# A change to a kernel

A Trainium2 kernel in raw Bass for eight cores. Each change is traced through the code before it is run; then its result is given, and at the end why.

## The inputs

From the reference program:

~~~python
kernel_name = 'mk_xattn_ffn_d4_seqx_r8_2d1d85'
~~~

The reference program's inputs, by name, type and shape, before any split over the cores:

~~~text
x: float32 [16, 64, 512]
ctx_4096: float32 [16, 64, 512]
mask_BxSxS2_ff0: float32 [16, 64, 64]
mask_1x1xSxS2_ff0: float32 [1, 1, 64, 64]
L0_xattn_Wq_w: float32 [512, 512]
L0_xattn_Wq_b: float32 [512]
L0_xattn_Wk_w: float32 [512, 512]
L0_xattn_Wk_b: float32 [512]
L0_xattn_fn_w: float32 [512]
L0_xattn_qn_w: float32 [512]
L0_xattn_kn_w: float32 [512]
L0_ffn_base_W: float32 [512, 512]
L0_ffn_gate_W: float32 [28, 512]
L0_ffn_lora_A: float32 [28, 8, 512]
L0_ffn_lora_B: float32 [28, 512, 8]
L1_xattn_wq: float32 [512, 4096]
L1_xattn_wk: float32 [512, 1024]
L1_xattn_wv: float32 [512, 1024]
L1_xattn_wo: float32 [4096, 512]
L1_ffn_weight_packed: int32 [8192, 16]
L1_ffn_weight_scale: float16 [8192, 1]
L1_ffn_weight_var_mask: bool [8192]
L1_ffn_bias: float32 [512]
L2_xattn_Wq: float32 [4096, 512]
L2_xattn_Wk: float32 [1024, 512]
L2_xattn_Wv: float32 [1024, 512]
L2_xattn_Wo: float32 [512, 4096]
L2_xattn_q_norm_w: float32 [128]
L2_xattn_k_norm_w: float32 [128]
L2_ffn_router_w: float32 [4, 512]
L2_ffn_A: float32 [4, 16, 512]
L2_ffn_B: float32 [4, 512, 16]
L3_xattn_Wq: float32 [512, 4096]
L3_xattn_Wk: float32 [512, 512]
L3_xattn_Wv: float32 [512, 512]
L3_xattn_Wo: float32 [4096, 512]
L3_ffn_W_base: float32 [512, 512]
L3_ffn_b_base: float32 [512]
L3_ffn_A_w: float32 [16, 512]
L3_ffn_B_w: float32 [512, 16]
L3_ffn_router_w: float32 [8, 512]
L3_ffn_cores: float32 [8, 16, 16]
~~~

## The kernel

This version passes the check below. Parts that the changes do not touch are left out, as marked.

~~~python
from contextlib import ExitStack
import concourse.bass as bass
import numpy as np
from concourse import mybir
F32 = mybir.dt.float32
F32R = mybir.dt.float32r
F16 = mybir.dt.float16
I32 = mybir.dt.int32
U32 = mybir.dt.uint32
U8 = mybir.dt.uint8
ALU = mybir.AluOpType
ACT = mybir.ActivationFunctionType
AX_X = mybir.AxisListType.X
P = 128
CORES = 8
B, S, D = 16, 64, 512
BPC = B // CORES
KC = D // P
HD = 128
HEADS = 32
GH = 4
GROUPS = HEADS // GH
NEG = -1.0e30
NKV = 8 * HD
C_BLK, C_COS, C_SIN, C_IOTA, C_END = 0, 128, 256, 384, 416
LAYERS = ("L1", "L2", "L3")
LAG_Q, LAG_S, LAG_P, LAG_O = 1, 2, 3, 4
STEPS = GROUPS + LAG_O
class Ffn:
    def __init__(self, name, phase, base, bias, experts, rank, mix, scale):
        self.name, self.phase, self.base, self.bias, self.experts, self.rank = name, phase, base, bias, experts, rank
        self.mix, self.scale = mix, scale
        self.wide = experts * rank
        self.chunks = 2 if self.wide > P else 1
        self.chunk = self.wide // self.chunks if self.chunks > 1 else P
        self.down = (rank if mix else self.wide) + experts
# ... lines 37 to 40 left out
FFNS = {f.name: f for f in (F0, F1, F2, F3)}
def layer_blocks(lay):
    out = []
    for i in range(STEPS):
        if i < GROUPS:
            out.append((lay, "q", i))
        if lay == "L3" and i == 0:
            out += [("L3", "k", "x"), ("L3", "v", "x")]
        if 0 <= i - LAG_O:
            out.append((lay, "o", i - LAG_O))
    return out
STREAM = [("L0", "q"), ("L0", "k"), ("L1", "k", 0), ("L1", "k", 1), ("L1", "v", 0), ("L1", "v", 1)]
# ... lines 53 to 55 left out
def weight_of(block):
    return block[:2] if block[0] == "L3" and block[1] != "q" and block[1] != "o" else block
WEIGHTS = list(dict.fromkeys(weight_of(b_) for b_ in STREAM if b_[0] != "F1"))
F1_BLOCK = STREAM.index(("F1", "base"))
RAW, SPLIT = 5, 4
AHEAD = 3
BLOCK = KC * D
DENSE = [b_ for b_ in STREAM if b_[1] in ("k", "q", "v")]
GATES = ["F0", "F2", "F3"]
for f_, before_ in (("F0", ("L2", "v", 0)), ("F2", ("L3", "k", "ctx")), ("F3", ("L3", "q", GROUPS - 1))):
    DENSE.insert(DENSE.index(before_) + 1, (f_, "gate"))
SPLIT_PHASES = [0, 1, 2, 3, 4, 6, 7]
GATE_PHASES = [FFNS[f_].phase for f_ in GATES]
TURNS = [("x", 0), ("L0", "q"), ("L0", "k"), ("L1", "k", 0), ("L1", "k", 1), ("x", 1), ("x", 2)]
# ... lines 70 to 72 left out
NORMED = [d_ for d_ in DENSE if d_[0] == "L2" and d_[1] in "kq"]
ROWS = [t_ for t_ in TURNS if t_[0] in ("L0", "L1", "L2", "L3")]
ROTATED = [t_ for t_ in ROWS if t_[0] == "L1"]
POOL_ADDS = [("L1", "k", 1)] + [("L1", "q", g_) for g_ in range(LAG_O, GROUPS)]
GROUP_USES = {lay_: [(lay_, g_) for g_ in range(GROUPS)] for lay_ in LAYERS}
SCORES = ["L0"] + GROUP_USES["L1"] + GROUP_USES["L2"] + GROUP_USES["L3"] + ["F3"]
PTURNS = ["L0", "F0"] + GROUP_USES["L1"] + GROUP_USES["L2"] + ["F2"] + GROUP_USES["L3"] + ["F3"]
TRANSPOSED = GROUP_USES["L1"] + GROUP_USES["L2"]
OUTS = GROUP_USES["L1"] + GROUP_USES["L2"] + GROUP_USES["L3"]
SUMS = ["L0", "F0", "L1", "F1", "L2", "F2", "L3", "F3"]
def build(nc, a, out):
    with ExitStack() as ctx:
        def sb(name, cols, dt=F32):
            return ctx.enter_context(nc.sbuf_tensor(name, [P, cols], dt))
        def sem(name):
            return ctx.enter_context(nc.semaphore(name))
        bank = [ctx.enter_context(nc.psum_tensor(f"bank{i}", [P, 512], F32)) for i in range(8)]
        dense_bank, turn_bank, score_bank, pt_bank, o_bank, sum_bank = bank[0:2], bank[2], bank[3], bank[4], bank[5:7], bank[7]
        x = sb("x", D)
        xn = sb("xn", D)
        xT, cT = [[sb(f"{n}_{p}", KC * P, F32R)[:, :].rearrange("p (c r) -> p c r", c=KC) for p in ("hi", "lo")] for n in ("xT", "cT")]
        raw = [sb(f"w_raw{i}", BLOCK) for i in range(RAW)]
        split = [[sb(f"w_{p}{i}", BLOCK, F32R) for p in ("hi", "lo")] for i in range(SPLIT)]
        l0_rows = sb("l0_rows", 2 * D)
        c_nat, feat = l0_rows[:, 0:D], l0_rows[:, D:2 * D]
        x32 = c_nat
        gate_w = sb("gate_w", KC * F0.down)
        identity, cst = sb("identity", P), sb("cst", C_END)
        bq_row, bk_row, fn_row = sb("bq_row", D), sb("bk_row", D), sb("fn_row", D)
        m1, m2 = sb("m1", 4 * S), sb("m2", 4 * S)
        up = {"F0": sb("up_F0", 2 * D), "F2": sb("up_F2", D), "F3": sb("up_F3", D)}
        cores = sb("cores", P)
        rows = [sb(f"rows{i}", D) for i in range(2)]
        rope_a, rope_b = sb("rope_a", D), sb("rope_b", D)
        squares = rope_b
        kT = [sb(f"kT{i}", NKV) for i in range(2)]
        v = [sb(f"v{i}", BPC * NKV) for i in range(2)]
        qT = [sb(f"qT{i}", GH * P) for i in range(2)]
        s_sb = sb("s_sb", 512)
        st_sb = sb("st_sb", 2 * P)
        probs = [sb(f"probs{i}", 512) for i in range(2)]
        pT = [sb(f"pT{i}", 512) for i in range(2)]
        oT = [[sb(f"oT_{p}{i}", GH * P, F32R)[:, :].rearrange("p (h r) -> p h r", h=GH) for p in ("hi", "lo")] for i in range(2)]
        hm = sb("hm", 2 * P)
        mT = sb("mT", P)
        packed, scale16, mask_words = sb("packed", 2 * D, I32), sb("scale16", 2 * D, F16), sb("mask_words", D // 2, I32)
        nib, scales = up["F0"][:, :].bitcast(I32), l0_rows[:, :]
        mask8 = mask_words[:, :].bitcast(U8)
        small = sb("small", 192)
        idx8 = sb("idx8", 8, U32)
        ident = identity[:, :]
# ... lines 124 to 150 left out
        o_full, o_hi, o_lo, wo_done = sem("o_full"), sem("o_hi"), sem("o_lo"), sem("wo_done")
# ... lines 152 to 158 left out
        zeroed, norm_ready = sem("zeroed"), sem("norm_ready")
        dve_step = sem("dve_step")
        def nth(uses, use):
            return uses.index(use) + 1
        def slot_loads(n):
            return len([m for m in range(n + 1) if m % RAW == n % RAW and m != F1_BLOCK])
        def at(*block_):
            return STREAM.index(block_)
        def summed(name):
            if name in LAYERS:
                return wo_done, nth(OUTS, (name, GROUPS - 1))
            return sum_full, nth([u for u in SUMS if u not in LAYERS], name)
        def used(n):
            block_ = STREAM[n]
            if block_[1] == "o":
                return wo_done, nth(OUTS, (block_[0], block_[2]))
            if block_[1] == "base":
                return summed(block_[0])
            return dense_full, nth(DENSE, block_)
        HALVES = [slice(0, BLOCK // 2), slice(BLOCK // 2, BLOCK)]
        def chunks(n):
            return [t[:, :].rearrange("p (c n) -> p c n", c=KC) for t in split[n % SPLIT]]
        def heads(ap):
            return ap.rearrange("p (h d) -> p h d", h=GH)
        def turned(ap):
            return ap.rearrange("p (c r) -> p c r", r=P)
        x_banks = (turn_bank, pt_bank)
        def l3_rows(of):
            return [(b if of == "x" else 1 - b, slice(b * S, (b + 1) * S)) for b in range(BPC)]
        START_TURNS = ("ctx", "feat")
        def split_with_q(lay, i):
            if lay != "L2":
                return [at(lay, "q", i) + AHEAD] if i < GROUPS else []
            if i == GROUPS:
                return [at(lay, "o", i - LAG_O) + AHEAD - 1]
            return [at(lay, "q", i) + AHEAD - 1] if 0 < i < GROUPS else []
        def split_with_o(lay, i):
            return [at(lay, "o", i - LAG_O) + AHEAD - (lay == "L2" and i < GROUPS)] if i >= LAG_O else []
        def last_group(lay):
            return lay, GROUPS - 1
        def phase_of(use):
            return SUMS.index(use if use in SUMS else use[0])
        def scored(use):
            return (st_full, nth(TRANSPOSED, use)) if use in TRANSPOSED else (s_full, nth(SCORES, use))
        block = ctx.enter_context(nc.Block())
        @block.sync
        def _(sp):
            sp.dma_start(x[:, :], a["x"]).then_inc(s_x, 16)
            sp.dma_start(c_nat, a["ctx"]).then_inc(s_ctx, 16)
            for n, name in enumerate(STREAM):
                if name == ("L0", "k"):
                    sp.dma_start(fn_row[:, :], a["fn"].partition_broadcast(P)).then_inc(s_fn, 16)
                if name == ("L1", "k", 1):
                    sp.dma_start(bq_row[:, :], a["bq"].partition_broadcast(P)).then_inc(s_row[0], 16)
                if name == ("L1", "v", 0):
                    sp.dma_start(bk_row[:, :], a["bk"].partition_broadcast(P)).then_inc(s_row[1], 16)
                    sp.dma_start(qk_raw, a["qkw"]).then_inc(s_row[1], 16)
                    sp.dma_start(cst[:, :], a["cst"]).then_inc(s_cst, 16)
                if name == ("F0", "base"):
                    sp.dma_start(gate_w[:, :], a["gF0"]).then_inc(s_gate, 16)
                    sp.dma_start(up["F0"][0:F0.chunk, :], a["upF0"]).then_inc(s_up0, 16)
                if name == ("L1", "q", 0):
                    sp.dma_start(m1[:, :], a["m1"]).then_inc(s_mask, 16)
                    sp.dma_start(m2[:, :], a["m2"]).then_inc(s_mask, 16)
                    sp.dma_start(norms, a["norms"]).then_inc(s_mask, 16)
                if name == ("L1", "q", 0):
                    sp.dma_start(packed[:, :], a["packed"]).then_inc(s_f1, 16)
                    sp.dma_start(scale16[:, :], a["scale16"]).then_inc(s_f1, 16)
                    sp.dma_start(mask_words[:, :], a["mask8"]).then_inc(s_f1, 16)
                if name == ("L1", "q", 5):
                    sp.dma_start(up["F2"][:, :], a["upF2"]).then_inc(s_up, 16)
                    sp.dma_start(up["F3"][:, :], a["upF3"]).then_inc(s_up, 16)
                    sp.dma_start(cores[:, :], a["cores"]).then_inc(s_up, 16)
                if name in (("L1", "q", 4), ("L3", "q", 4)):
                    f = F2 if name[0] == "L1" else F3
                    sp.wait_ge(dense_full, nth(DENSE, ((F0 if f is F2 else F2).name, "gate")))
                    sp.dma_start(gate_w[:, 0:KC * f.down], a["g" + f.name]).then_inc(s_gate, 16)
                if name == ("L1", "q", 4):
                    sp.wait_ge(x_added, nth(SUMS, "L0"))
                    sp.dma_start(bq_row[:, :], a["biasF1"].partition_broadcast(P)).then_inc(s_bias[0], 16)
                    sp.dma_start(bk_row[:, :], a["biasF3"].partition_broadcast(P)).then_inc(s_bias[1], 16)
                if n == F1_BLOCK:
                    continue
                if n >= RAW:
                    sp.wait_ge(w_lo, n - RAW + 1)
                sp.dma_start(raw[n % RAW][:, :], a["w"][WEIGHTS.index(weight_of(name))]).then_inc(raw_loaded[n % RAW], 16)
            sp.wait_ge(x_added, nth(SUMS, "F3"))
            sp.dma_start(out, x[:, :]).then_inc(s_out, 16)
            sp.wait_ge(s_out, 16)
        @block.gpsimd
        def _(pool):
            pool.memset(eps5, 1e-5)
            pool.memset(eps6, 1e-6).then_inc(eps_ready, 1)
            pool.memset(hm[:, :], 0.0)
            for area in v:
                ins = pool.memset(area[:, :], 0.0)
            ins.then_inc(zeroed, 1)
            rope_after = {at(*use) + AHEAD: [use] for use in POOL_ADDS if use[1] == "q"}
            rope_after[at("L1", "v", 1)] = [use for use in POOL_ADDS if use[1] == "k"]
            for n, name in enumerate(STREAM):
                for use in rope_after.get(n, []):
                    m = ROWS.index(use)
                    pool.wait_ge(rotated, nth(ROTATED, use))
                    pool.wait_ge(turn_full, nth(TURNS, ROWS[m - 2]))
                    nc.gpsimd.tensor_tensor(rows[m % 2][:, :], rope_a[:, :], rope_b[:, :], ALU.add).then_inc(rows_ready, 1)
                for f, after in ((F1, ("F1", "base")), (F3, ("F3", "base"))):
                    if name == after:
                        pool.wait_ge(xn_ready, f.phase + 1)
                        pool.wait_ge(s_bias[f is F3], 16)
                        row = bk_row if f is F3 else bq_row
                        nc.gpsimd.tensor_tensor(x[:, :], x[:, :], row[:, :], ALU.add).then_inc(bias_added, 1)
        @block.scalar
        def _(act):
            def high_half(n, j):
                if n >= len(STREAM):
                    return
                if n == F1_BLOCK:
                    act.wait_ge(f1_ready, 2 * j + 2)
                elif j == 0:
                    act.wait_ge(raw_loaded[n % RAW], 16 * slot_loads(n))
                if j == 0 and n >= SPLIT:
                    act.wait_ge(*used(n - SPLIT))
                half = HALVES[j]
                nc.scalar.activation(split[n % SPLIT][0][:, half], raw[n % RAW][:, half], ACT.Copy).then_inc(w_hi, 1)
            def high_w(n):
                high_half(n, 0)
                high_half(n, 1)
            steps = [0]
            def chain(ins):
                steps[0] += 1
                ins.then_inc(act_step, 1)
                act.wait_ge(act_step, steps[0])
            def root(dst, src, scale, eps, done):
                chain(nc.scalar.activation(dst, src, ACT.Ln, scale=scale, bias=eps))
                nc.scalar.activation(dst, dst, ACT.Exp, scale=-0.5).then_inc(done, 1)
            def norm_x(phase):
                act.wait_ge(var_x, phase + 1)
                root(rstd, mv[:, 1:2], 1.0, eps5, root_x)
            def norm_heads(use):
                act.wait_ge(var_heads, nth(NORMED, use))
                root(rn, ss, 1.0 / HD, eps5, root_heads)
            def high_turned(use, dst):
                n = START_TURNS.index(use)
                act.wait_ge(start_full, n + 1)
                nc.scalar.activation(dst, turned(o_bank[n][:, :]), ACT.Copy).then_inc(start_hi, 1)
            def by_half(area, j):
                return area[:, j * 2:j * 2 + 2, :]
            def x_turned(phase, j):
                if j == 0:
                    act.wait_ge(x_half, phase + 1)
                else:
                    act.wait_ge(turn_full, nth(TURNS, ("x", phase)))
                return turned(x_banks[j][:, 0:2 * P])
            def high_x(phase):
                for j in range(2):
                    src = x_turned(phase, j)
                    nc.scalar.activation(by_half(xT[0], j), src, ACT.Copy).then_inc(x_hi, 1)
            def plain_x(phase):
                for j in range(2):
                    src = x_turned(phase, j)
                    ins = nc.scalar.activation(by_half(turned(x32), j), src, ACT.Copy)
                    ins.then_inc(turn_free if phase == F2.phase and j else x_plain, 1)
            def copy_turned(use, dst, src, scale=1.0):
                act.wait_ge(turn_full, nth(TURNS, use))
                nc.scalar.activation(dst, src, ACT.Copy, scale=scale).then_inc(turn_free, 1)
            def turned_keys(lay, j):
                use = (lay, "k", j)
                src = heads(turn_bank[:, :])
                if lay != "L3":
                    if lay == "L2":
                        act.wait_ge(norm_ready, 1)
                    copy_turned(use, heads(kT[LAYERS.index(lay)][:, j * D:(j + 1) * D]), src, norm_w if lay == "L2" else 1.0)
                    return
                act.wait_ge(st_full, nth(TRANSPOSED, last_group("L1")))
                act.wait_ge(turn_full, nth(TURNS, use))
                dst = kT[0][:, :].rearrange("p (h b k) -> p h b k", h=4, b=BPC)
                for i, (b, place) in enumerate(l3_rows(j)):
                    ins = nc.scalar.activation(dst[:, :, b, place], src[:, :, i * S:(i + 1) * S], ACT.Copy)
                ins.then_inc(turn_free, 1)
            def values(lay, j):
                use = (lay, "v", j)
                n = DENSE.index(use)
                act.wait_ge(dense_full, n + 1)
                act.wait_ge(zeroed, 1)
                src = dense_bank[n % 2]
                if lay == "L3":
                    act.wait_ge(o_full, nth(OUTS, last_group("L1")))
                    for b, place in l3_rows(j):
                        ins = nc.scalar.activation(v[0][place, b * D:(b + 1) * D], src[place, :], ACT.Copy)
                else:
                    for b in range(BPC):
                        place = slice((1 - b) * S, (2 - b) * S)
                        ins = nc.scalar.activation(v[LAYERS.index(lay)][place, b * NKV + j * D:b * NKV + (j + 1) * D], src[place, :], ACT.Copy)
                ins.then_inc(dense_free[n % 2], 1)
            def square_heads(use):
                n = DENSE.index(use)
                act.wait_ge(dense_full, n + 1)
                act.wait_ge(rows_ready, ROWS.index(use))
                nc.scalar.activation(squares[:, :], dense_bank[n % 2][:, :], ACT.Square).then_inc(squared, 1)
            def exp_scores(use, width, scale, total=None):
                act.wait_ge(s_shift, nth(SCORES, use))
                sv = s_sb[:, 0:width]
                if total is None:
                    nc.scalar.activation(sv, sv, ACT.Exp, scale=scale).then_inc(s_exp, 1)
                else:
                    nc.scalar.activation(sv, sv, ACT.Exp, scale=scale, accum_out=total).then_inc(s_exp, 1)
            def copy_probs(use, width=512, rows_=P, scale=1.0):
                n = PTURNS.index(use)
                act.wait_ge(pt_full, n + 1)
                if n >= 2 and PTURNS[n - 2] in OUTS:
                    act.wait_ge(o_full, nth(OUTS, PTURNS[n - 2]))
                elif n >= 2:
                    act.wait_ge(*summed(PTURNS[n - 2]))
                nc.scalar.activation(pT[n % 2][0:rows_, 0:width], pt_bank[0:rows_, 0:width], ACT.Copy, scale=scale).then_inc(pt_ready, 1)
            def copy_scores_t(use):
                n = TRANSPOSED.index(use)
                act.wait_ge(st_full, n + 1)
                act.wait_ge(s_full, SCORES.index(use))
                nc.scalar.activation(st_sb[:, :], score_bank[:, 2 * P:4 * P], ACT.Copy).then_inc(st_ready, 1)
            def high_o(use):
                n = OUTS.index(use)
                act.wait_ge(o_full, n + 1)
                if n >= 2:
                    act.wait_ge(wo_done, n - 1)
                dst = oT[n % 2][0].rearrange("p h (b r) -> p b h r", b=BPC)
                nc.scalar.activation(dst, o_bank[n % 2][:, :].rearrange("p (b h r) -> p b h r", b=BPC, h=GH), ACT.Copy).then_inc(o_hi, 1)
            nc.scalar.preload_act_table_set("natural_log_exp_and_others")
            act.dma_start(ident, a["ident"]).then_inc(s_ident, 16)
            act.wait_ge(eps_ready, 1)
            norm_x(0)
            act.wait_ge(s_ctx, 16)
            nc.scalar.activation(squares[:, :], c_nat, ACT.Square, accum_out=feat_ss).then_inc(squared, 1)
            act.wait_ge(squared, 1)
            root(feat_r, feat_ss, 1.0 / D, eps6, root_l0)
            high_x(0)
            high_w(at("L0", "q"))
            high_turned("ctx", cT[0])
            high_turned("feat", oT[0][0])
            high_w(at("L0", "k"))
# ... lines 398 to 419 left out
            def ffn(f, between=None):
                act.wait_ge(gate_in, 2 + ("F0", "F2", "F3").index(f.name) + 1)
                if f.mix:
                    nc.scalar.activation(gates[:, 0:f.experts], gates[:, 0:f.experts], ACT.Exp, accum_out=gate_a).then_inc(gate_out, 1)
                else:
                    nc.scalar.activation(gate_e, gate_d, ACT.Exp).then_inc(gate_out, 1)
                if between:
                    between()
                copy_probs(f.name, f.chunks * P, f.chunk, 1.0 if f.mix else f.scale)
                if f.mix:
                    act.wait_ge(s_full, nth(SCORES, f.name))
                    nc.scalar.activation(mT[:, :], score_bank[:, 0:P], ACT.Copy, scale=f.scale).then_inc(mx_ready, 1)
            def copy_queries(use):
                n = OUTS.index(use)
                if n >= 2:
                    act.wait_ge(*scored(OUTS[n - 2]))
                copy_turned((use[0], "q", use[1]), qT[n % 2][:, :].rearrange("p (b h r) -> p h b r", b=BPC, h=GH),
                            turn_bank[:, :].rearrange("p (h b r) -> p h b r", h=GH, b=BPC))
# ... lines 438 to 522 left out
            def between():
                turned_keys("L3", "ctx")
                high_half(at("L3", "k", "x"), 0)
# ... lines 526 to 537 left out
        def _(dve):
            steps = [0]
            def mark(ins):
                steps[0] += 1
                ins.then_inc(dve_step, 1)
                return steps[0]
            def chain(ins):
                dve.wait_ge(dve_step, mark(ins))
            def low_w(n):
                if n >= len(STREAM):
                    return
                dve.wait_ge(w_hi, 2 * n + 2)
                hi, lo = split[n % SPLIT]
                nc.vector.tensor_tensor(lo[:, :], raw[n % RAW][:, :], hi[:, :].bitcast(F32), ALU.subtract).then_inc(w_lo, 1)
            def low_turned(use, hi, lo):
                n = START_TURNS.index(use)
                dve.wait_ge(start_hi, n + 1)
                nc.vector.tensor_tensor(lo, turned(o_bank[n][:, :]), hi.bitcast(F32), ALU.subtract).then_inc(start_lo, 1)
            def low_x(phase):
                for j in range(2):
                    dve.wait_ge(x_hi, 2 * SPLIT_PHASES.index(phase) + j + 1)
                    of = lambda area: area[:, 2 * j:2 * j + 2, :]
                    nc.vector.tensor_tensor(of(xT[1]), turned(x_banks[j][:, 0:2 * P]), of(xT[0]).bitcast(F32), ALU.subtract)\
                        .then_inc(turn_free if j else x_lo, 1)
            def layer_norm(phase, between=None):
                chain(nc.vector.bn_stats(stats, x[:, :]))
                nc.vector.bn_aggr(mv, stats).then_inc(var_x, 1)
                if between:
                    between()
                dve.wait_ge(root_x, phase + 1)
                if phase >= 1:
                    dve.wait_ge(turn_full, nth(TURNS, ("x", phase - 1)))
                nc.vector.tensor_scalar(xn[:, :], x[:, :], mv[:, 0:1], rstd, ALU.subtract, ALU.mult).then_inc(xn_ready, 1)
            def add_sum(name, biases=0):
                if biases:
                    dve.wait_ge(bias_added, biases)
                dve.wait_ge(*summed(name))
                nc.vector.tensor_tensor(x[:, :], sum_bank[:, :], x[:, :], ALU.add).then_inc(x_added, 1)
                dve.wait_ge(x_added, nth(SUMS, name))
            def rows_of(use):
                n = ROWS.index(use)
                if n >= 1:
                    dve.wait_ge(rows_ready, n)
                if n >= 2:
                    dve.wait_ge(turn_full, nth(TURNS, ROWS[n - 2]))
                return rows[n % 2][:, :]
            def rope(use):
# ... lines 585 to 594 left out
                nc.vector.tensor_tensor(tb[:, :, 0:h2], src[:, :, h2:HD], table(C_SIN, h2), ALU.mult)
                nc.vector.tensor_tensor(tb[:, :, h2:HD], src[:, :, 0:h2], table(C_SIN + h2, h2), ALU.mult).then_inc(rotated, 1)
                dve.wait_ge(rotated, nth(ROTATED, use))
                dve.sem_inc(dense_free[n % 2], 1)
                if use not in POOL_ADDS:
                    nc.vector.tensor_tensor(dst, rope_a[:, :], rope_b[:, :], ALU.add).then_inc(rows_ready, 1)
            def norm_heads(use):
                n = DENSE.index(use)
                dst = rows_of(use)
                dve.wait_ge(squared, 3 + nth(NORMED, use))
                nc.vector.tensor_reduce(ss, heads(squares[:, :]), AX_X, ALU.add).then_inc(var_heads, 1)
                dve.wait_ge(root_heads, nth(NORMED, use))
                nc.vector.tensor_tensor(heads(dst), heads(dense_bank[n % 2][:, :]), rn.unsqueeze(2).to_broadcast([P, GH, HD]), ALU.mult)\
                    .then_inc(rows_ready, 1)
                dve.wait_ge(rows_ready, nth(ROWS, use))
                dve.sem_inc(dense_free[n % 2], 1)
            def copy_rows(use):
                n = DENSE.index(use)
                dst = rows_of(use)
                dve.wait_ge(dense_full, n + 1)
                nc.vector.tensor_copy(dst, dense_bank[n % 2][:, :]).then_inc(rows_ready, 1)
                dve.wait_ge(rows_ready, nth(ROWS, use))
                dve.sem_inc(dense_free[n % 2], 1)
            def take_rows(use):
                {"L1": rope, "L2": norm_heads, "L3": copy_rows}[use[0]](use)
            def gates_top2(f, bank_):
# ... lines 621 to 627 left out
                chain(nc.vector.max(top8, logits))
                nc.vector.tensor_tensor(gate_d, top8[:, 1:2], top8[:, 0:1], ALU.subtract).then_inc(gate_in, 1)
                chain(nc.vector.max_index(idx8[:, :], top8, logits))
                chain(nc.vector.tensor_copy(idxf, idx8[:, 0:2]))
# ... lines 632 to 640 left out
            def gates_all(f, bank_):
                e, r = f.experts, f.rank
                chain(nc.vector.tensor_reduce(gate_d, bank_[:, r:r + e], AX_X, ALU.max))
                nc.vector.tensor_scalar(gates[:, 0:e], bank_[:, r:r + e], gate_d, None, ALU.subtract).then_inc(gate_in, 1)
                dve.wait_ge(gate_out, 3)
                chain(nc.vector.reciprocal(gate_r, gate_a))
                return bank_[:, 0:r].unsqueeze(1).to_broadcast([P, e, r])
            def middle(f):
                n = DENSE.index((f.name, "gate"))
                dve.wait_ge(dense_full, n + 1)
                dve.wait_ge(zeroed, 1)
                h = (gates_all if f.mix else gates_top2)(f, dense_bank[n % 2])
                e = f.experts
                nc.vector.scalar_tensor_tensor(out=hm[:, 0:f.wide].rearrange("p (e r) -> p e r", e=e), in0=h, scalar=gate_r,
                                               in1=gates[:, 0:e].unsqueeze(2).to_broadcast([P, e, f.rank]),
                                               op0=ALU.mult, op1=ALU.mult).then_inc(p_ready, 1)
                dve.wait_ge(p_ready, nth(PTURNS, f.name))
                dve.sem_inc(dense_free[n % 2], 1)
            def f1_nibbles(part):
                if part:
                    chain(nc.vector.tensor_scalar(packed[:, :], packed[:, :], 15, None, ALU.bitwise_and))
                else:
                    chain(nc.vector.tensor_scalar(nib, packed[:, :], 4, 15, ALU.logical_shift_right, ALU.bitwise_and))
            def f1_scales(part):
                if part:
                    chain(nc.vector.tensor_tensor(scales, scale16[:, :], scales, ALU.mult))
                else:
                    dve.wait_ge(s_f1, 3 * 16)
                    chain(nc.vector.tensor_scalar(scales, mask8, 0.5, 0.5, ALU.mult, ALU.add))
            def f1_weight(half):
                dve.wait_ge(w_lo, F1_BLOCK - RAW + 1)
                dst = raw[F1_BLOCK % RAW][:, HALVES[half]].rearrange("p (s n) -> p s n", s=2)
                of_half = slice(half * D, (half + 1) * D)
                for part, src in enumerate((packed[:, :], nib)):
                    nc.vector.scalar_tensor_tensor(out=dst[:, part, :], in0=src[:, of_half], scalar=-8.0, in1=scales[:, of_half],
                                                   op0=ALU.add, op1=ALU.mult).then_inc(f1_ready, 1)
# ... lines 677 to 687 left out
            def l0_rows_of(j):
                return rows[ROWS.index(("L0", j)) % 2][:, :]
            def add_bias(j, row):
                n = DENSE.index(("L0", j))
                dve.wait_ge(dense_full, n + 1)
                nc.vector.tensor_tensor(l0_rows_of(j), dense_bank[n % 2][:, :], row[:, :], ALU.add).then_inc(gate_in, 1)
                dve.wait_ge(gate_in, n + 1)
                dve.sem_inc(dense_free[n % 2], 1)
            def scale_rows(j):
                dve.wait_ge(root_l0, 2 + ("q", "k").index(j))
                nc.vector.tensor_scalar(l0_rows_of(j), l0_rows_of(j), r0[j], None, ALU.mult).then_inc(rows_ready, 1)
# ... lines 699 to 720 left out
            chain(nc.vector.tensor_reduce(mx[:, 0:1], sv, AX_X, ALU.max))
            nc.vector.tensor_scalar(sv, sv, mx[:, 0:1], None, ALU.subtract).then_inc(s_shift, 1)
            dve.wait_ge(s_exp, 1)
            chain(nc.vector.reciprocal(rc[:, 0:1], sm[:, 0:1]))
# ... lines 725 to 729 left out
            def attend(lay):
# ... lines 731 to 733 left out
                def shift_scores(use):
                    dve.wait_ge(p_ready, PTURNS.index(use))
                    dve.wait_ge(s_full, nth(SCORES, use))
                    src = score_bank[:, 0:4 * w].rearrange("p (j k) -> p j k", j=4)
                    if not wide:
                        m = m1 if lay == "L1" else m2
                        nc.vector.scalar_tensor_tensor(out=s_sb[:, 0:4 * w], in0=score_bank[:, 0:4 * w], scalar=float(HD) ** -0.5, in1=m[:, :],
                                                       op0=ALU.mult, op1=ALU.add).then_inc(s_free, 1)
                        dve.wait_ge(s_free, nth(SCORES, use))
                        src = sv
                    chain(nc.vector.tensor_reduce(mx, src, AX_X, ALU.max))
                    nc.vector.tensor_tensor(sv, src, mx.unsqueeze(2).to_broadcast([P, 4, w]), ALU.subtract).then_inc(s_shift, 1)
                def low_o(use):
                    n = OUTS.index(use)
                    dve.wait_ge(o_hi, n + 1)
                    hi, lo = [o.rearrange("p h (b r) -> p b h r", b=BPC) for o in oT[n % 2]]
                    nc.vector.tensor_tensor(lo, o_bank[n % 2][:, :].rearrange("p (b h r) -> p b h r", b=BPC, h=GH), hi.bitcast(F32),
                                            ALU.subtract).then_inc(o_lo, 1)
                def probabilities(use):
                    dve.wait_ge(s_exp, nth(SCORES, use))
                    chain(nc.vector.tensor_reduce(sm, sv, AX_X, ALU.add))
                    chain(nc.vector.reciprocal(rc, sm))
                    n = OUTS.index(use)
                    if n >= 2:
                        dve.wait_ge(pt_full, nth(PTURNS, OUTS[n - 2]))
                    dst = probs[n % 2][:, 0:4 * w].rearrange("p (j k) -> p j k", j=4)
                    nc.vector.tensor_tensor(dst, sv, rc.unsqueeze(2).to_broadcast([P, 4, w]), ALU.mult).then_inc(p_ready, 1)
                for i in range(STEPS):
                    if 0 <= i - LAG_O and i < GROUPS:
# ... lines 763 to 843 left out
        def _(pe):
            def stream(dst, n, lhs, first, last, high=None, low=None, between={}):
                whi, wlo = chunks(n)
                def high_low():
                    for c in range(KC):
                        if c == 0:
                            pe.wait_ge(w_lo, n + 1)
                        yield nc.tensor.matmul(dst, lhs(c)[0], wlo[:, c, :], start=False, stop=last and not low and c == KC - 1)
                def low_high():
                    for c in range(KC):
                        if low:
                            low(c)
                        yield nc.tensor.matmul(dst, lhs(c)[1], whi[:, c, :], start=False, stop=last and bool(low) and c == KC - 1)
# ... lines 857 to 862 left out
                def both():
                    yield from high_low() if low else low_high()
                    yield from low_high() if low else high_low()
# ... lines 866 to 869 left out
            def high_of(phase):
                def wait(c):
                    if c % 2 == 0:
                        pe.wait_ge(x_hi, 2 * SPLIT_PHASES.index(phase) + c // 2 + 1)
                return wait
            def low_of(phase):
                def wait(c):
                    if c == 0:
                        pe.wait_ge(x_lo, SPLIT_PHASES.index(phase) + 1)
                    elif c == 2:
                        pe.wait_ge(turn_free, nth(TURNS, ("x", phase)))
                return wait
            def x_rows(c):
                return [p[:, c, :] for p in xT]
            def ctx_rows(c):
                return [p[:, c, :] for p in cT]
            def dense(use, lhs, phase=None, between={}):
                n = DENSE.index(use)
                w = STREAM.index(use)
                if n >= 2:
                    pe.wait_ge(dense_free[n % 2], (n - 2) // 2 + 1)
                waits = (high_of(phase), low_of(phase)) if phase is not None else (None, None)
                stream(dense_bank[n % 2][:, :], w, lhs, True, True, *waits, between).then_inc(dense_full, 1)
            def gate(f):
                n = DENSE.index((f.name, "gate"))
# ... lines 895 to 905 left out
                ins.then_inc(dense_full, 1)
            def turn(use, src, every_second=False):
                n = TURNS.index(use)
                if n >= 1:
                    pe.wait_ge(turn_free, n)
                for c in range(KC):
                    if every_second:
                        part = src[:, (c // 2) * 256:(c // 2 + 1) * 256].rearrange("p (r s) -> p s r", s=2)[:, c % 2, :]
                    else:
                        part = src[:, c * P:(c + 1) * P]
                    dst = turn_bank[:, c * P:(c + 1) * P]
                    if use[0] == "x":
                        dst = x_banks[c // 2][:, (c % 2) * P:(c % 2 + 1) * P]
                    ins = nc.tensor.transpose(dst, part, ident)
                    if c == KC // 2 - 1 and use[0] == "x":
                        ins.then_inc(x_half, 1)
                ins.then_inc(turn_full, 1)
            def turn_start(use, src):
                for c in range(KC):
                    ins = nc.tensor.transpose(o_bank[START_TURNS.index(use)][:, c * P:(c + 1) * P], src[:, c * P:(c + 1) * P], ident)
                ins.then_inc(start_full, 1)
            def turn_x(phase):
                if phase:
                    pe.wait_ge(pt_ready, max([0] + [nth(PTURNS, u) for u in PTURNS if phase_of(u) < phase]))
                pe.wait_ge(xn_ready, phase + 1)
                turn(("x", phase), xn[:, :], phase == F1.phase)
            def turn_rows(use):
                pe.wait_ge(rows_ready, nth(ROWS, use))
                turn(use, rows[ROWS.index(use) % 2][:, :])
            def base(f, last, between={}):
                return stream(sum_bank[:, :], STREAM.index((f.name, "base")), x_rows, True, last, high_of(f.phase), low_of(f.phase), between)
            def turn_middle(f):
                n = PTURNS.index(f.name)
                pe.wait_ge(p_ready, n + 1)
                pe.wait_ge(pt_ready, n)
                for c in range(f.chunks):
                    ins = nc.tensor.transpose(pt_bank[0:f.chunk, c * P:(c + 1) * P], hm[:, c * f.chunk:(c + 1) * f.chunk], ident)
                ins.then_inc(pt_full, 1)
            def mix(f):
                n = PTURNS.index(f.name)
                pe.wait_ge(s_up, 3 * 16)
                pe.wait_ge(pt_ready, n + 1)
                nc.tensor.matmul(score_bank[:, 0:P], cores[:, :], pT[n % 2][:, 0:P], start=True, stop=True).then_inc(s_full, 1)
            def experts_up(f):
                n = PTURNS.index(f.name)
                pe.wait_ge(*((s_up0, 16) if f is F0 else (s_up, 3 * 16)))
                pe.wait_ge(pt_ready, n + 1)
                if f.mix:
                    pe.wait_ge(mx_ready, 1)
                mid = mT if f.mix else pT[n % 2]
                for c in range(f.chunks):
                    ins = nc.tensor.matmul(sum_bank[:, :], mid[0:f.chunk, c * P:(c + 1) * P], up[f.name][0:f.chunk, c * D:(c + 1) * D],
                                           start=not f.base and c == 0, stop=c == f.chunks - 1)
                ins.then_inc(sum_full, 1)
            def keep_clock(times):
                for _ in range(times):
                    nc.tensor.matmul(score_bank[:, :], cT[0][:, 0, :], cT[0].rearrange("p c r -> p (c r)"), start=True, stop=True)
# ... lines 963 to 968 left out
            dense(("L0", "q"), x_rows, 0)
            pe.wait_ge(start_lo, len(START_TURNS))
            dense(("L0", "k"), lambda c: [o[:, c, :] for o in oT[0]])
            dense(("L1", "k", 0), ctx_rows)
# ... lines 973 to 982 left out
            pe.wait_ge(p_ready, 1)
            nc.tensor.transpose(pt_bank[:, 0:P], s_sb[:, 0:P], ident).then_inc(pt_full, 1)
            turn_rows(("L1", "k", 0))
            pe.wait_ge(pt_ready, 1)
            nc.tensor.matmul(sum_bank[:, :], pT[0][:, 0:P], feat, start=True, stop=True).then_inc(sum_full, 1)
            turn_rows(("L1", "k", 1))
            dense(("L2", "v", 0), ctx_rows)
# ... lines 990 to 997 left out
            def attend(lay):
# ... lines 999 to 1001 left out
                for i in range(STEPS):
                    def scores(g):
                        use = (lay, g)
                        keys = "x" if wide else 0 if g < GROUPS // 2 else 1
                        pe.wait_ge(turn_free, max(nth(TURNS, u) for u in ((lay, "q", g), (lay, "k", keys))))
                        q = qT[OUTS.index(use) % 2]
                        if wide:
                            pe.wait_ge(s_shift, SCORES.index(use))
                            for j in range(4):
                                at = (g // 2) * 2 * P + (j // 2) * P
                                for h in range(2):
                                    ins_ = nc.tensor.matmul(score_bank[h * S:(h + 1) * S, j * P:(j + 1) * P], q[:, j * P + h * S:j * P + (h + 1) * S],
                                                           kT[0][:, at:at + P], start=True, stop=True)
                            ins_.then_inc(s_full, 1)
                        else:
                            pe.wait_ge(s_free, SCORES.index(use))
                            for b in range(BPC):
                                rows_, at = (1 - b) * S, g * P + (1 - b) * S
                                ins_ = nc.tensor.matmul(score_bank[rows_:rows_ + S, 2 * P:4 * P], kT[LAYERS.index(lay)][:, at:at + S],
                                                       q[:, b * 256:(b + 1) * 256], start=True, stop=True)
                            ins_.then_inc(st_full, 1)
                    def output(g):
                        n = OUTS.index((lay, g))
                        pe.wait_ge(pt_ready, nth(PTURNS, (lay, g)))
                        if n >= 2:
                            pe.wait_ge(o_lo, n - 1)
                        p_ = pT[PTURNS.index((lay, g)) % 2]
                        for b in range(BPC):
                            of_b = v[0][:, b * D + (g // 2) * HD:][:, 0:HD] if wide else v[LAYERS.index(lay)][:, b * NKV + g * HD:][:, 0:HD]
                            ins_ = nc.tensor.matmul(o_bank[n % 2][:, b * 256:(b + 1) * 256], of_b, p_[:, b * 256:(b + 1) * 256] if wide else p_[:, 0:256],
                                                    start=True, stop=True)
                        ins_.then_inc(o_full, 1)
                    def turn_probs(g):
                        n = PTURNS.index((lay, g))
                        slot = OUTS.index((lay, g)) % 2
                        pe.wait_ge(p_ready, n + 1)
                        pe.wait_ge(pt_ready, n)
                        for j in range(4 if wide else 2):
                            ins_ = nc.tensor.transpose(pt_bank[:, j * P:(j + 1) * P], probs[slot][:, j * P:(j + 1) * P], ident)
                        ins_.then_inc(pt_full, 1)
                    if 0 <= i - LAG_O and i < GROUPS:
                        output(i - LAG_O)
# ... lines 1044 to 1062 left out
                    if 0 <= i - LAG_O:
# ... lines 1064 to 1070 left out
                        def next_parts():
                            output(g + 1)
                            if i < GROUPS + LAG_S - 1:
                                scores(i + 1 - LAG_S)
                        if GROUPS - 1 <= i < STEPS - 1:
                            ahead[3] = next_parts
                        o_waits = [lambda c: c == 0 and pe.wait_ge(o_hi, n + 1), lambda c: c == 0 and pe.wait_ge(o_lo, n + 1)]
                        stream(sum_bank[:, :], STREAM.index((lay, "o", g)), lambda h: [o[:, h, :] for o in oT[n % 2]], g == 0, g == GROUPS - 1,
                               *o_waits, ahead).then_inc(wo_done, 1)
# ... lines 1080 to 1105 left out
def kernel(**inputs):
# ... lines 1107 to 1109 left out
    def by_input(m):
        return m.reshape(KC, P, m.shape[1]).transpose(1, 0, 2).reshape(P, KC * m.shape[1])
    def pad(m, n):
        out = np.zeros((n,) + m.shape[1:], m.dtype)
        out[:m.shape[0]] = m
        return out
# ... lines 1116 to 1125 left out
    for lay, (q, o, k, v) in by_layer.items():
# ... lines 1127 to 1138 left out
    cst[:, C_COS:C_COS + HD] = np.tile(np.concatenate([np.cos(ang), np.cos(ang)], axis=1), (BPC, 1))
    cst[:, C_SIN:C_SIN + HD] = np.tile(np.concatenate([-np.sin(ang), np.sin(ang)], axis=1), (BPC, 1))
# ... lines 1141 to 1147 left out
    shared = {
# ... lines 1149 to 1156 left out
        "m2": np.tile(m2, (2, 4)),
# ... lines 1158 to 1168 left out
    for core in range(CORES):
        own = slice(core * BPC, (core + 1) * BPC)
        m1 = np.tile(f["mask_BxSxS2_ff0"][own][::-1].transpose(1, 0, 2).reshape(S, BPC * S), (2, 2))
# ... lines 1172 to 1175 left out
    aps = {k: nc.dram_tensor(f"in_{k}", v.shape, mybir.dt.from_np(v.dtype), kind="ExternalInput").ap() for k, v in maps[0].items()}
    out = nc.dram_tensor("out_x", (P, D), F32, kind="ExternalOutput").ap()
# ... lines 1178 to 1181 left out
~~~

## The check

Each version is built for the chip and then run in the instruction-level simulator with its race detector on. The run must end, and the outputs must be finite and agree with the reference within bounds. A version can fail by a data race, a semaphore race, a deadlock, NaN or inf, wrong values, a read of memory that it has not written, or a refusal by the build. The simulator fills memory that was never written with NaN and refuses most reads of bytes that still belong to an earlier tile. The race detector takes semaphore waits and drains, with what follows from them, as order. Queue order serves between TensorE's matmuls and transposes, except in the row-tile case below; on another engine it does not order a compute instruction's write after an earlier compute instruction's read, whatever the distance. It also counts as data races, when nothing orders them, two engines on one PSUM bank and 32-partition quadrant, reads included; two matmuls from different row tiles of one tiling mode into one bank and quadrant; and two Pool instructions in which different Q7 cores both read or both write the same 16 partitions, the cores being counted from each operand's start partition. A wait on an engine's compute instruction covers its earlier compute instructions. Most reads of SBUF or PSUM bytes last written under another tensor's name are refused, padding included.

## Change 1, to the kernel above

~~~diff
--- before.py
+++ after.py
@@ -86,8 +86,10 @@
             return ctx.enter_context(nc.sbuf_tensor(name, [P, cols], dt))
         def sem(name):
             return ctx.enter_context(nc.semaphore(name))
-        bank = [ctx.enter_context(nc.psum_tensor(f"bank{i}", [P, 512], F32)) for i in range(8)]
-        dense_bank, turn_bank, score_bank, pt_bank, o_bank, sum_bank = bank[0:2], bank[2], bank[3], bank[4], bank[5:7], bank[7]
+        o_banks = ctx.enter_context(nc.psum_tensor("o_banks", [P, 2 * 512], F32))
+        bank = [ctx.enter_context(nc.psum_tensor(f"bank{i}", [P, 512], F32)) for i in range(6)]
+        dense_bank, turn_bank, score_bank, pt_bank, sum_bank = bank[0:2], bank[2], bank[3], bank[4], bank[5]
+        o_by_batch = o_banks[:, :].rearrange("p (b f) -> p b f", b=BPC)[:, :, 0:256]
         x = sb("x", D)
         xn = sb("xn", D)
         xT, cT = [[sb(f"{n}_{p}", KC * P, F32R)[:, :].rearrange("p (c r) -> p c r", c=KC) for p in ("hi", "lo")] for n in ("xT", "cT")]
@@ -106,7 +108,7 @@
         rope_a, rope_b = sb("rope_a", D), sb("rope_b", D)
         squares = rope_b
         kT = [sb(f"kT{i}", NKV) for i in range(2)]
-        v = [sb(f"v{i}", BPC * NKV) for i in range(2)]
+        v = [sb(f"v{i}", NKV) for i in range(2)]
         qT = [sb(f"qT{i}", GH * P) for i in range(2)]
         s_sb = sb("s_sb", 512)
         st_sb = sb("st_sb", 2 * P)
@@ -249,10 +251,7 @@
         def _(pool):
             pool.memset(eps5, 1e-5)
             pool.memset(eps6, 1e-6).then_inc(eps_ready, 1)
-            pool.memset(hm[:, :], 0.0)
-            for area in v:
-                ins = pool.memset(area[:, :], 0.0)
-            ins.then_inc(zeroed, 1)
+            pool.memset(hm[:, :], 0.0).then_inc(zeroed, 1)
             rope_after = {at(*use) + AHEAD: [use] for use in POOL_ADDS if use[1] == "q"}
             rope_after[at("L1", "v", 1)] = [use for use in POOL_ADDS if use[1] == "k"]
             for n, name in enumerate(STREAM):
@@ -300,7 +299,7 @@
             def high_turned(use, dst):
                 n = START_TURNS.index(use)
                 act.wait_ge(start_full, n + 1)
-                nc.scalar.activation(dst, turned(o_bank[n][:, :]), ACT.Copy).then_inc(start_hi, 1)
+                nc.scalar.activation(dst, turned(o_banks[:, n * D:(n + 1) * D]), ACT.Copy).then_inc(start_hi, 1)
             def by_half(area, j):
                 return area[:, j * 2:j * 2 + 2, :]
             def x_turned(phase, j):
@@ -339,16 +338,13 @@
                 use = (lay, "v", j)
                 n = DENSE.index(use)
                 act.wait_ge(dense_full, n + 1)
-                act.wait_ge(zeroed, 1)
                 src = dense_bank[n % 2]
                 if lay == "L3":
                     act.wait_ge(o_full, nth(OUTS, last_group("L1")))
                     for b, place in l3_rows(j):
                         ins = nc.scalar.activation(v[0][place, b * D:(b + 1) * D], src[place, :], ACT.Copy)
                 else:
-                    for b in range(BPC):
-                        place = slice((1 - b) * S, (2 - b) * S)
-                        ins = nc.scalar.activation(v[LAYERS.index(lay)][place, b * NKV + j * D:b * NKV + (j + 1) * D], src[place, :], ACT.Copy)
+                    ins = nc.scalar.activation(v[LAYERS.index(lay)][:, j * D:(j + 1) * D], src[:, :], ACT.Copy)
                 ins.then_inc(dense_free[n % 2], 1)
             def square_heads(use):
                 n = DENSE.index(use)
@@ -381,7 +377,7 @@
                 if n >= 2:
                     act.wait_ge(wo_done, n - 1)
                 dst = oT[n % 2][0].rearrange("p h (b r) -> p b h r", b=BPC)
-                nc.scalar.activation(dst, o_bank[n % 2][:, :].rearrange("p (b h r) -> p b h r", b=BPC, h=GH), ACT.Copy).then_inc(o_hi, 1)
+                nc.scalar.activation(dst, o_by_batch.rearrange("p b (h r) -> p b h r", h=GH), ACT.Copy).then_inc(o_hi, 1)
             nc.scalar.preload_act_table_set("natural_log_exp_and_others")
             act.dma_start(ident, a["ident"]).then_inc(s_ident, 16)
             act.wait_ge(eps_ready, 1)
@@ -552,7 +548,7 @@
             def low_turned(use, hi, lo):
                 n = START_TURNS.index(use)
                 dve.wait_ge(start_hi, n + 1)
-                nc.vector.tensor_tensor(lo, turned(o_bank[n][:, :]), hi.bitcast(F32), ALU.subtract).then_inc(start_lo, 1)
+                nc.vector.tensor_tensor(lo, turned(o_banks[:, n * D:(n + 1) * D]), hi.bitcast(F32), ALU.subtract).then_inc(start_lo, 1)
             def low_x(phase):
                 for j in range(2):
                     dve.wait_ge(x_hi, 2 * SPLIT_PHASES.index(phase) + j + 1)
@@ -747,7 +743,7 @@
                     n = OUTS.index(use)
                     dve.wait_ge(o_hi, n + 1)
                     hi, lo = [o.rearrange("p h (b r) -> p b h r", b=BPC) for o in oT[n % 2]]
-                    nc.vector.tensor_tensor(lo, o_bank[n % 2][:, :].rearrange("p (b h r) -> p b h r", b=BPC, h=GH), hi.bitcast(F32),
+                    nc.vector.tensor_tensor(lo, o_by_batch.rearrange("p b (h r) -> p b h r", h=GH), hi.bitcast(F32),
                                             ALU.subtract).then_inc(o_lo, 1)
                 def probabilities(use):
                     dve.wait_ge(s_exp, nth(SCORES, use))
@@ -922,7 +918,7 @@
                 ins.then_inc(turn_full, 1)
             def turn_start(use, src):
                 for c in range(KC):
-                    ins = nc.tensor.transpose(o_bank[START_TURNS.index(use)][:, c * P:(c + 1) * P], src[:, c * P:(c + 1) * P], ident)
+                    ins = nc.tensor.transpose(o_banks[:, START_TURNS.index(use) * D + c * P:][:, 0:P], src[:, c * P:(c + 1) * P], ident)
                 ins.then_inc(start_full, 1)
             def turn_x(phase):
                 if phase:
@@ -1023,12 +1019,13 @@
                     def output(g):
                         n = OUTS.index((lay, g))
                         pe.wait_ge(pt_ready, nth(PTURNS, (lay, g)))
-                        if n >= 2:
-                            pe.wait_ge(o_lo, n - 1)
+                        if n >= 1:
+                            pe.wait_ge(o_lo, n)
                         p_ = pT[PTURNS.index((lay, g)) % 2]
                         for b in range(BPC):
-                            of_b = v[0][:, b * D + (g // 2) * HD:][:, 0:HD] if wide else v[LAYERS.index(lay)][:, b * NKV + g * HD:][:, 0:HD]
-                            ins_ = nc.tensor.matmul(o_bank[n % 2][:, b * 256:(b + 1) * 256], of_b, p_[:, b * 256:(b + 1) * 256] if wide else p_[:, 0:256],
+                            keys = slice(0, P) if wide else slice((1 - b) * S, (2 - b) * S)
+                            of_b = v[0][:, b * D + (g // 2) * HD:][:, 0:HD] if wide else v[LAYERS.index(lay)][keys, g * HD:(g + 1) * HD]
+                            ins_ = nc.tensor.matmul(o_by_batch[:, b, :], of_b, p_[keys, b * 256:(b + 1) * 256] if wide else p_[keys, 0:256],
                                                     start=True, stop=True)
                         ins_.then_inc(o_full, 1)
                     def turn_probs(g):
~~~

### Trace

1. The hunks in order.
 (a) PSUM: one `o_banks` tensor of 1024 fp32 plus six single banks. `sum_bank` becomes `bank[5]`, and the view `o_by_batch` is new.
 (b) `v[i]` shrinks from 2048 to 1024 columns.
 (c) The Pool memsets of `v` go, and `zeroed` moves to the `hm` memset.
 (d) `high_turned` reads `o_banks[:, n * D:(n + 1) * D]`.
 (e) `values` loses its `zeroed` wait and does one full-height copy for L1/L2.
 (f) `high_o` reads `o_by_batch`.
 (g) `low_turned`, as (d).
 (h) `low_o`, as (f).
 (i) `turn_start` writes `o_banks`.
 (j) `output` waits `o_lo >= n` for n >= 1, contracts over 64 keys outside L3, and writes one bank per batch.

2. PSUM space. `o_banks` is 1024 × 4 = 4096 bytes per partition, two banks. Six more banks make eight, the whole 16 KiB. It is allocated first, so its halves fall on bank boundaries. `bank` has indices 0..5, and the unpacking uses 0, 1, 2, 3, 4, 5. Six targets become five, matching the values on the right.

3. The view. `"p (b f) -> p b f"` with b=2 gives f=512, and the slice keeps 0:256. `o_by_batch[:, b, :]` is [128, 256] starting at column 512·b, so each matmul stays inside one 2 KiB bank. Splitting the last 256 into h=4, r=64 gives free steps 512, 64, 1. That is three free dims, the same number as `oT`'s `p b h r` view, so `tensor_tensor` takes no more dims than before. One ScalarE or VectorE read now spans two banks; the Trainium skill, in its advanced engine details, says trn2 allows several PSUM banks to be read by one instruction. Only one input of `low_o` is in PSUM.

4. Start transposes. `o_banks[:, START_TURNS.index(use) * D + c * P:][:, 0:P]` has ctx at 0..511 and feat at 512..1023. The reads by `high_turned` and `low_turned` use the same ranges, and every column is written before `start_full`. Can output 0 overwrite them early? PE executes `pe.wait_ge(start_lo, len(START_TURNS))` before the dense of ("L0", "k"), and each `start_lo` follows `start_hi`. Both readers have therefore finished long before output 0.

5. Contents of `v`. For L1, j=0 writes columns 0:512 and j=1 writes 512:1024 on all 128 rows, from a [128, 512] dense bank. The old code put batch b's rows at `slice((1 - b) * S, (2 - b) * S)`, copied from the same rows of `src`; the two halves together cover all rows at the same columns. The new tile is that data without the zero blocks. L2 does the same in `v[1]`. No byte of `v[0]` or `v[1]` needs the memset any longer.

6. L3 in the smaller `v[0]`. `b * D:(b + 1) * D` ends at 1024, so it fits. `l3_rows("x")` gives (0, rows 0:64) and (1, rows 64:128); "ctx" gives (1, rows 0:64) and (0, rows 64:128). Together they cover both column halves on all rows. The last read, b=1, g=7, covers 512 + 3·128 to 1024. ACT's write over L1's data is held by `act.wait_ge(o_full, nth(OUTS, last_group("L1")))`, after the last L1 matmul.

7. Does an output read `v` before it is written? `output` waits for `pt_ready`, an increment by ACT's `copy_probs`; `values`, which writes `v` for L1, L2 and L3's ctx rows, is on ACT too, and a wait on an engine's instruction covers earlier ones. Where attend places each call is partly left out, but no line of the diff moves a call.

8. `zeroed`. The remaining printed waiter is `middle`: `dve.wait_ge(zeroed, 1)`. The `hm` memset now increments it once. The earlier increment sat on the last memset and also reached 1. Nothing waits for a second increment.

9. Numbers in `output`. In L1/L2, scores for batch b use key rows `(1 - b) * S`, and the score rows sit there too. After the softmax, `turn_probs` transposes two 128-column blocks, so `pT[:, 0:256]` has keys on partitions, batch 1 at 0..63 and batch 0 at 64..127, with the 256 (h, r) columns shared. For b=0 keys = 64:128; for b=1 keys = 0:64. The stationary operand is `v[...][keys, g * HD:(g + 1) * HD]`, [64, 128]; the moving operand is [64, 256], starting at the same partition. The old product summed the other 64 rows against zero, so the value is unchanged. In L3 keys = 0:128 and columns `b * 256` remain. g=7 ends at column 1024.

10. Row tiles. b=0 contracts from partition 64 and b=1 from partition 0, two different row tiles that may overlap in time. A shared bank and quadrant would be a collision. Here `o_by_batch[:, b, :]` sends b=0 to the first bank and b=1 to the second, so they never meet. The next group's b=0 uses the same row tile in the same bank, and is behind a semaphore as well. Start partitions 0 and 64 are row positions the Trainium skill lists in its TensorE page.

11. Completion. `o_full` rides on b=1 only, and b=0 is on another row tile. Can b=0 still be running? The TensorE page measures matmuls as finishing in program order, packed tiles included, and calls one increment on the last tile sound. The check's rule that a wait covers the engine's earlier instructions agrees.

12. Reuse of both banks. For n=0 there is no wait (step 4). For n=1 the wait is `o_lo >= 1`: `low_o` of group 0 has read both banks, and it waited on `o_hi >= 1`, so ACT's read has finished too. Middle: n=8 waits 8, L1's last group. Last: n=23 waits 23. ACT and DVE never read one use together, since `low_o` starts after `o_hi`. Every reader of use n-1 precedes every writer of use n.

13. Does the tighter wait make a cycle? For i from 4 to 6, PE runs output(i-4), then the wo stream of the same group, whose low pass waits `o_lo >= n + 1`. The next output then asks for a value already seen. For i from 7 to 10, `ahead[3] = next_parts` puts output(g+1) inside the stream of g. It now asks for o_lo of g, which that same stream wants for its low pass.
 - The chain is o_full(g), issued earlier; then `high_o`, whose `wo_done >= n - 1` concerns uses up to n-2, already streamed; then `low_o`.
 - A cycle would need ACT or DVE to wait, ahead of that pair, on something PE issues between the two points, chiefly scores(i-1), which follows output(g+1).
 - At i=7 that is scores(6), at i=8 scores(7), belonging to the next step's work by the lag LAG_S=2.
 - Weight splitting at `at(lay, "o", g) + 3` reuses the slot of block o-1, used earlier, so it adds no edge.
 The interleaving on ACT and DVE within attend, and the placing of `between` in stream, are left out; the printed lines show no cycle.

14. Unwritten PSUM. Columns 256:512 of each half hold old start transposes during attention and are never read then. Each matmul has `start=True, stop=True` on its own bank, so neither batch clears the other's bits mid-sum.

15. Weighing. Layout, values, bank reuse and row tiles close on printed lines. The riskiest access is output(g+1) writing both banks just after group g; `pe.wait_ge(o_lo, n)` closes it against both readers, and the separate banks close it between row tiles. What remains is a deadlock around `next_parts` if an unseen ACT or DVE order put later scores before group g's split. The forecast is a pass.

Verdict before the run: it passes the check (chance of passing: 82 in 100).

### Result

The version passed the check. It also gave the right result on a Trainium2 chip.

## Why change 1 passed

A near version failed with a data race:

~~~text
PsumBankConflict: PSUM bank conflict (core 0): PE WRITE(o_banks) and the earlier DVE READ(o_banks) both use PSUM bank 0, partitions 0-31, and nothing orders them: the earlier instruction is DVE instruction #134 and engine PE is only synchronized with DVE instructions through #132.
Prior Instruction I-1318 : DVE TensorTensor wait:S[o_hi]>=4 out=[dt.float32r@oT_lo1_set:[[512, 128], [64, 2], [128, 4], [1, 64]]] in=[dt.float32@o_banks_set+256:[[1024, 128], [512, 2], [1, 256]], dt.float32@oT_hi1_set:[[512, 128], [64, 2], [128, 4], [1, 64]]] op=AluOpType.subtract  update:S[o_lo]++1
[cut]
~~~

From that version to this one:

~~~diff
--- before.py
+++ after.py
@@ -90,5 +90,5 @@
         bank = [ctx.enter_context(nc.psum_tensor(f"bank{i}", [P, 512], F32)) for i in range(6)]
         dense_bank, turn_bank, score_bank, pt_bank, sum_bank = bank[0:2], bank[2], bank[3], bank[4], bank[5]
-        o_by_batch = o_banks[:, :].rearrange("p (b s f) -> p s b f", b=BPC, s=2)
+        o_by_batch = o_banks[:, :].rearrange("p (b f) -> p b f", b=BPC)[:, :, 0:256]
         x = sb("x", D)
         xn = sb("xn", D)
@@ -378,5 +378,5 @@
                     act.wait_ge(wo_done, n - 1)
                 dst = oT[n % 2][0].rearrange("p h (b r) -> p b h r", b=BPC)
-                nc.scalar.activation(dst, o_by_batch[:, n % 2, :, :].rearrange("p b (h r) -> p b h r", h=GH), ACT.Copy).then_inc(o_hi, 1)
+                nc.scalar.activation(dst, o_by_batch.rearrange("p b (h r) -> p b h r", h=GH), ACT.Copy).then_inc(o_hi, 1)
             nc.scalar.preload_act_table_set("natural_log_exp_and_others")
             act.dma_start(ident, a["ident"]).then_inc(s_ident, 16)
@@ -744,5 +744,5 @@
                     dve.wait_ge(o_hi, n + 1)
                     hi, lo = [o.rearrange("p h (b r) -> p b h r", b=BPC) for o in oT[n % 2]]
-                    nc.vector.tensor_tensor(lo, o_by_batch[:, n % 2, :, :].rearrange("p b (h r) -> p b h r", h=GH), hi.bitcast(F32),
+                    nc.vector.tensor_tensor(lo, o_by_batch.rearrange("p b (h r) -> p b h r", h=GH), hi.bitcast(F32),
                                             ALU.subtract).then_inc(o_lo, 1)
                 def probabilities(use):
@@ -1020,11 +1020,11 @@
                         n = OUTS.index((lay, g))
                         pe.wait_ge(pt_ready, nth(PTURNS, (lay, g)))
-                        if n >= 2:
-                            pe.wait_ge(o_lo, n - 1)
+                        if n >= 1:
+                            pe.wait_ge(o_lo, n)
                         p_ = pT[PTURNS.index((lay, g)) % 2]
                         for b in range(BPC):
                             keys = slice(0, P) if wide else slice((1 - b) * S, (2 - b) * S)
                             of_b = v[0][:, b * D + (g // 2) * HD:][:, 0:HD] if wide else v[LAYERS.index(lay)][keys, g * HD:(g + 1) * HD]
-                            ins_ = nc.tensor.matmul(o_by_batch[:, n % 2, b, :], of_b, p_[keys, b * 256:(b + 1) * 256] if wide else p_[keys, 0:256],
+                            ins_ = nc.tensor.matmul(o_by_batch[:, b, :], of_b, p_[keys, b * 256:(b + 1) * 256] if wide else p_[keys, 0:256],
                                                     start=True, stop=True)
                         ins_.then_inc(o_full, 1)
~~~

The easiest place to break was bank reuse between consecutive groups. The check counts two engines in one PSUM bank and 32-partition quadrant as a conflict, reads included; the PSUM skill page says the same of the chip, whatever the columns.

Each group writes both halves of `o_banks`, one bank per batch. `pe.wait_ge(o_lo, n)` from n = 1 on holds group n until `low_o` of group n-1 has read them; that `low_o` waited for `o_hi`, so ACT's read is over too.

The near version put groups into column halves by `n % 2`, still in the same two banks, and kept `o_lo >= n - 1`. Its DVE read waits `o_hi>=4`, so it is n = 3, at `o_banks_set+256`. The message does not number the PE instruction, but the code leaves only the matmuls of n = 4: once the start transposes are over, PE writes `o_banks` in `output` alone, and from n = 5 on the wait is for at least `o_lo >= 4`, the end of n = 3. On `o_lo`, n = 4 waited only for 3, the end of n = 2. PE was synchronized through DVE #132, while the read is #134. That is where `next_parts` first puts output(4) inside group 3's stream; outputs 1 to 3 each follow the stream of the group before, whose own `o_waits` had waited on `o_lo`.

In the starting kernel `o_bank[n % 2]` gave neighbours different banks, so `n - 1` sufficed. Within a group, `o_by_batch[:, b, :]` keeps the two row tiles in separate banks.

The trace in hindsight. Step 12 decided it, with step 10 for the row tiles. Step 13 has a false detail: "Weight splitting at `at(lay, "o", g) + 3` reuses the slot of block o-1". For L2 with i below GROUPS, `split_with_o` subtracts one, so the offset is 2 and the slot is that of the block two before; its conclusion survives. No other false step was found on recounting. Step 7 (placing of `values`) and step 13 (interleaving in attend, `between` in stream) rested on left-out lines. The run settles the doubt in step 15: no deadlock around `next_parts`. The chip run gave the right result with the two-bank reads of step 3 and the 64-row matmuls of steps 9 and 10.

To carry over. When a change spreads each group's PSUM output over the banks the next group also writes, recount the reuse wait per bank rather than per column range: the wait must cover the immediately preceding group's last reader, especially where the next output is issued inside that group's stream.
